# A change to a kernel

A Trainium2 kernel in raw Bass. Each change is traced through the code before it is run; then its result is given, and at the end why.

## The inputs

From the reference program:

~~~python
kernel_name = 'mk_prb_d1_jaxref_r8_66ae17'
_drawn_inputs = setup_inputs
def setup_inputs(seed: int=0):
    np.random.seed(seed)
    _w = jnp.asarray
    def _L0_attn_setup():
        import jax, jax.numpy as jnp
        import numpy as np
        HIDDEN = 256
        HEADS = 16
        HEAD_DIM = HIDDEN // HEADS
        NEG = -10000000000.0
        key = jax.random.key(seed)
        k1, k2, k3 = jax.random.split(key, 3)
        x = jax.random.normal(k1, (2, 256, HIDDEN), dtype=jnp.float32)
        w_qkv = jax.random.normal(k2, (HIDDEN, 3 * HIDDEN), dtype=jnp.float32) / np.sqrt(HIDDEN)
        w_out = jax.random.normal(k3, (HIDDEN, HIDDEN), dtype=jnp.float32) / np.sqrt(HIDDEN)
        return {'x': x, 'w_qkv': w_qkv, 'w_out': w_out}
    _L0_attn_in = _L0_attn_setup()
    def _L0_ffn_setup():
        import jax, jax.numpy as jnp
        import numpy as np
        BF16 = jnp.bfloat16
        E4M3 = jnp.float8_e4m3fn
        FEATURES = 256
        HIDDEN = 1024
        B, S = (4, 256)
        def _qdot(x, w, out_dtype=BF16):
            return jnp.dot(x.astype(E4M3), w.astype(E4M3), preferred_element_type=out_dtype)
        key = jax.random.key(seed)
        k1, k2, k3 = jax.random.split(key, 3)
        x = jax.random.normal(k1, (B, S, FEATURES), dtype=BF16)
        w_gating = jax.random.normal(k2, (2, FEATURES, HIDDEN), dtype=jnp.float32) / np.sqrt(FEATURES)
        w_linear = jax.random.normal(k3, (HIDDEN, FEATURES), dtype=jnp.float32) / np.sqrt(HIDDEN)
        return {'x': x, 'w_gating': w_gating, 'w_linear': w_linear}
    _L0_ffn_in = _L0_ffn_setup()
    _d = {'L0_attn_x': _L0_attn_in['x'], 'L0_attn_w_qkv': _L0_attn_in['w_qkv'], 'L0_attn_w_out': _L0_attn_in['w_out'], 'L0_ffn_w_gating': _L0_ffn_in['w_gating'], 'L0_ffn_w_linear': _L0_ffn_in['w_linear']}
    _x0 = _d['L0_attn_x']
    _d['L0_attn_x'] = jax.random.normal(jax.random.fold_in(jax.random.key(seed), 1), (16, 256, 256), dtype=_x0.dtype)
    del _x0
    return _d
def setup_inputs(seed=0):
    import zlib
    import numpy as np
    out = dict(_drawn_inputs(seed))
    spreads = {}
    factors = {}
    for name, (base, spread) in spreads.items():
        noise = np.random.default_rng([zlib.crc32(name.encode()), seed]).standard_normal(out[name].shape)
        drawn = base * np.exp(spread * noise) if base else spread * noise
        out[name] = jnp.asarray(drawn.astype(out[name].dtype))
    for name, factor in factors.items():
        out[name] = (out[name] * factor).astype(out[name].dtype)
    return out
~~~

## The kernel

This version passes the check below. Parts that the changes do not touch are left out, as marked.

~~~python
from contextlib import ExitStack
import concourse.bass as bass
from concourse import mybir
F32 = mybir.dt.float32
F32R = mybir.dt.float32r
BF16 = mybir.dt.bfloat16
FP8 = mybir.dt.float8e4
ALU = mybir.AluOpType
ACT = mybir.ActivationFunctionType
AXIS_X = mybir.AxisListType.X
P = 128
EPS = 1e-5
MASKED = -1e30
def attention_ffn(nc, x, w_qkv, w_out, w_gating, w_linear, out):
    B, S, D = x.shape
    H = 16
    DH = D // H
    HID = w_linear.shape[0]
    KD = D // P
    TILES = B * S // P
    CT = 4
    C = CT * P
    CHUNKS = TILES // CT
    J = HID // P
    QT = S // P
    HG = 4
    PAIRS = H // 2
    UNITS = 6
    NB = 4
    ROW = P // 2 - 1
    WARM_UP = 30
    Q_SCALE = DH ** -0.5
    QLO, QHI, KHI, KLO = range(4)
    x_tiles = x.rearrange("b (t p) d -> p (b t) d", p=P)
    out_tiles = out.rearrange("b (t p) d -> b p t d", p=P)
    xt_store = nc.dram_tensor("xt_store", (B, P, 2 * KD, S), F32, kind="Internal").ap()
    ctx = ExitStack()
    with ctx:
        def sb(name, shape, dt):
            return ctx.enter_context(nc.sbuf_tensor(name, shape, dt))
        def sem(name):
            return ctx.enter_context(nc.semaphore(name))
# ... lines 43 to 49 left out
        wg8 = sb("wg8", [P, 2, KD, HID], FP8)
        wl8 = sb("wl8", [P, J, D], FP8)
        xn = sb("xn", [P, CT, D], F32)
        xt_part = sb("xt_part", [P, 2, KD, C], F32R)
        def xt_home(c):
            return stack[NB - 1][:, 0:PAIRS // 2, :, :].rearrange("p (a k h) z s -> p a k (h z s)", a=2, k=KD) if c == 1 else xt_part
# ... lines 56 to 59 left out
        act8 = [sb("act8", [P, J, C], FP8), act_spare]
# ... lines 61 to 66 left out
        ident = sb("ident", [P, P], F32)
        zeros = sb("zeros", [2 * DH, S], F32)
        causal = sb("causal", [P, QT, P], BF16)
        masked = sb("masked", [P, 3, 512], BF16)
        xs = [sb(f"xs{i}", [P, 2, KD, S], F32R) for i in range(2)]
        qk_part = sb("qk_part", [P, 2, 4, S], F32R)
        v_aug = [sb(f"v_aug{i}", [P, QT, H, 2 * DH], F32) for i in range(3)]
        row_max = sb("row_max", [P, 2, QT, H], F32)
        neg_max = [sb(f"neg_max{i}", [PAIRS, S], F32R) for i in range(2)]
        qk_raw = w_raw[:, 1, :].rearrange("p (g a s) -> p g a s", g=2, a=2)
        y = [w_raw[:, 0, i * QT * D:(i + 1) * QT * D].rearrange("p (t d) -> p t d", t=QT) for i in range(2)]
        r_den = sb("r_den", [P, 2, 2, S // 32], F32)
        o_by_q = wg8[:, :, :, :].rearrange("p g k n -> p (g k n)").bitcast(F32).rearrange("p (u c n) -> p u c n", u=2, c=2)
        ot_raw = xn[:, 2:4, :]
        o_norm = xn[:, 0:2, :]
        ot_part = xt_part[:, :, :, 0:S]
        ps = ctx.enter_context(nc.psum_tensor("ps", [P, 8, 512], F32))
        max_ps, exp_ps, pv_ps, misc = ps[:, 0:3, :], ps[:, 3:5, :], ps[:, 5, :], ps[:, 6:8, :]
        gate_ps, up_ps = [max_ps[:, 0, :], max_ps[:, 1, :]], [max_ps[:, 2, :], pv_ps]
        down_ps = [exp_ps[:, 0, :], exp_ps[:, 1, :]]
        def xt_ps(c, k):
            return exp_ps[:, k, :] if c == 0 else misc[:, k, :]
        x0_in = [sem(f"x0_in{i}") for i in range(2)]
        x_in = [sem(f"x_in{i}") for i in range(CHUNKS - 1)]
        wg_in = [sem(f"wg_in{i}") for i in range(2)]
        wl_in, wq_in = sem("wl_in"), sem("wq_in")
        wg_cast = [sem(f"wg_cast{i}") for i in range(2)]
        wl_cast, wq_scaled, wq_hi_done, wq_split = sem("wl_cast"), sem("wq_scaled"), sem("wq_hi_done"), sem("wq_split")
# ... lines 95 to 109 left out
        neg_done = [sem(f"neg_done{i}") for i in range(2)]
# ... lines 111 to 113 left out
        pv_ready, o_by_q_done = sem("pv_ready"), sem("o_by_q_done")
        den_done, o_norm_done = sem("den_done"), sem("o_norm_done")
        ot_ready, ot_hi, ot_lo, ot_used = sem("ot_ready"), sem("ot_hi"), sem("ot_lo"), sem("ot_used")
        y_done = sem("y_done")
        y_stored = [sem(f"y_stored{i}") for i in range(2)]
        ot_lo_last, out_ready, y_last = sem("ot_lo_last"), sem("out_ready"), sem("y_last")
        def exp_banks(b, n):
            return max_ps[:, 0:2, :] if b == B - 1 and n in (2, 4) else exp_ps
        def pv_bank(b, c):
            return max_ps[:, 2, :] if b == B - 1 and c == 0 else pv_ps
        def maxt_bank(b, c):
            return misc[:, 1, :] if b == B - 1 else misc[:, 1 - c, :]
        def y_bank(b, t):
            return exp_ps[:, t, 0:D] if b == B - 1 else misc[:, 0, t * D:(t + 1) * D]
        def by_batch(b):
            return b < B - 2
        block = ctx.enter_context(nc.Block())
        def at(c, n):
            return isinstance(c, int) and c == n
        def by_head(w, which):
            return w.rearrange("p (g j u d) -> p g u d j", g=2, u=2, d=DH) if which < 2 else w
        def by_row(w, which):
            return w.rearrange("p (g u d j) -> p g u d j", g=2, u=2, d=DH) if which < 2 else w
        def settled(eng):
            eng.nop(nofuse=True)
        def has(b):
            return 0 <= b < B
        @block.sync
        def _(sp):
            def load_x(c, n, done):
                sp.dma_start(xres[:, c * CT:(c + n) * CT, :], x_tiles[:, c * CT:(c + n) * CT, :]).then_inc(done, 16)
            for i in range(2):
                half = slice(i * CT // 2, (i + 1) * CT // 2)
                sp.dma_start(xres[:, half, :], x_tiles[:, half, :]).then_inc(x0_in[i], 16)
            def load_wg(i):
                half = slice(i * HID // 2, (i + 1) * HID // 2)
                sp.dma_start(wg_raw[:, :, :, half].rearrange("p g k n -> p (g k) n"),
                             w_gating.rearrange("g (k p) n -> p (g k) n", p=P)[:, :, half]).then_inc(wg_in[i], 16)
            load_wg(0)
            load_x(1, 1, x_in[0])
# ... lines 154 to 157 left out
            def store_xt(c):
                sp.wait_ge(xt_lo, KD * (c + 1))
                for i in range(C // S):
                    sp.dma_start(xt_store[bass.ds(c * (C // S) + i, 1)].rearrange("b p k s -> (b p) k s"),
                                 xt_home(c)[:, :, :, i * S:(i + 1) * S].rearrange("p a k s -> p (a k) s").bitcast(F32)
                                 ).then_inc(xt_stored, 16)
# ... lines 164 to 167 left out
            for c in range(1, CHUNKS - 3):
# ... lines 169 to 175 left out
                sp.dma_start(stack[c - 1][3:P:4, :, :, :].rearrange("p j a s -> p (j a) s").bitcast(F32),
                             zeros[:, :].unsqueeze(1).broadcast_to([2 * DH, 2 * PAIRS, S])).then_inc(stack_zero, 16)
            sp.wait_ge(stack_zero, 16 * NB)
            for i in range(NB):
# ... lines 180 to 182 left out
            def load_xs(b):
                if b >= 2:
                    sp.wait_ge(v_ready, b - 1)
                if b == 2:
                    sp.wait_ge(xt_stored, 16 * B)
                sp.dma_start(xs[b % 2][:, :, :, :].rearrange("p a k s -> p (a k) s").bitcast(F32),
                             xt_store[b]).then_inc(xs_in[b % 2], 16)
            def fill_stack(b, g):
                sp.wait_ge(qk_lo[g], b + 1)
                if b >= NB:
                    sp.wait_ge(exp_ready, UNITS * (b - NB) + 3 * (g + 1))
                half = slice(4 * g, 4 * g + 4)
                for slot, parts in enumerate((slice(QHI, KLO), slice(QHI, KLO + 1, 2), slice(QLO, KLO, 2))):
                    sp.dma_start(stack[b % NB][slot:P:4, half, :, :].bitcast(F32),
                                 qk_part[:, g, parts, :].bitcast(F32)).then_inc(stacked[g], 16)
            def place_max(b, c):
                sp.wait_ge(neg_done[c], b + 1)
                sp.dma_start(stack[b % NB][ROW:P:64, 4 * c:4 * c + 4, 0, :].bitcast(F32),
                             neg_max[c][:, :].bitcast(F32)).then_inc(neg_in[c], 16)
            def store_y(b):
                if b == B - 1:
                    for t in range(QT):
                        sp.wait_ge(y_last, t + 1)
                        sp.dma_start(out_tiles[b][:, t, :], y[b % 2][:, t, :]).then_inc(y_stored[b % 2], 16)
                else:
                    sp.wait_ge(y_done, b + 1)
                    sp.dma_start(out_tiles[b], y[b % 2][:, :, :]).then_inc(y_stored[b % 2], 16)
# ... lines 210 to 238 left out
        def _(pool):
            chain = [0]
            def link(ins):
                chain[0] += 1
                ins.then_inc(const_step, 1)
                pool.wait_ge(const_step, chain[0])
# ... lines 245 to 251 left out
            def find_rstd(c):
                pool.wait_ge(stats_done, c + 1)
                settled(pool)
                nc.gpsimd.tensor_scalar(var_eps[:], mean_var[:, :, 1], EPS, None, ALU.add).then_inc(eps_added, 1)
                pool.wait_ge(eps_added, c + 1)
                nc.gpsimd.tensor_tensor(rstd[:], var_eps[:], minus_half[:], ALU.pow).then_inc(rstd_done, 1)
            nc.gpsimd.memset(zeros[:, :], 0.0).then_inc(v_ones, 1)
            nc.gpsimd.memset(v_aug[2][:, :, :, :], 1.0).then_inc(v_ones, 1)
            find_rstd(0)
            find_rstd(1)
            def add_ffn(c, i):
                pool.wait_ge(ffn_done, 2 * c + i + 1)
                t = c * CT + 2 * i
                nc.gpsimd.tensor_tensor(xres[:, t:t + 2, :], xres[:, t:t + 2, :], ffn[:, i], ALU.add).then_inc(residual_done, 1)
            def split_qk(b, g):
                pool.wait_ge(qk_hi[g], b + 1)
                nc.gpsimd.tensor_tensor(qk_part[:, g, QLO:KLO + 1:3, :], qk_raw[:, g, :, :], qk_part[:, g, QHI:KLO, :].bitcast(F32),
                                        ALU.subtract).then_inc(qk_lo[g], 1)
            for c in range(CHUNKS):
                if 1 <= c < CHUNKS - 1:
                    pool.wait_ge(xn_done, c + 2)
                if c == 1:
                    pool.wait_ge(wq_in, 32)
                    nc.gpsimd.tensor_scalar(w_raw[:, :, 0:D], w_raw[:, :, 0:D], Q_SCALE, None, ALU.mult).then_inc(wq_scaled, 1)
                if c >= 2:
                    add_ffn(c - 2, 1)
# ... lines 278 to 287 left out
            add_ffn(CHUNKS - 1, 0)
            add_ffn(CHUNKS - 1, 1)
            def mask(b, n):
                pool.wait_ge(exp_done, UNITS * b + n + 1)
                width = P if n % 3 == 0 else 2 * P
                diag = arena[:, n, :, :].rearrange("p e (h q) -> p (e h) q", q=width)[:, :, 0:P]
                nc.gpsimd.affine_select(diag, diag, pattern=[[0, 1024 // width], [1, P]], compare_op=ALU.is_ge, fill=0.0,
                                        base=0, channel_multiplier=-1).then_inc(p_masked[n // 3], 1)
            def split_ot(b, c):
                n = 2 if by_batch(b) else 1
                half = slice(c, c + n)
                pool.wait_ge(ot_hi, 2 * b + c + n)
                nc.gpsimd.tensor_tensor(ot_part[:, 1, half, :], ot_raw[:, half, :], ot_part[:, 0, half, :].bitcast(F32),
                                        ALU.subtract).then_inc(ot_lo, n)
            for s in range(B):
                if has(s - 2):
                    mask(s - 2, 5)
                if has(s - 3):
                    split_ot(s - 3, 0)
                if s >= 1 and has(s + 1):
                    split_qk(s + 1, 0)
                if has(s - 1):
                    mask(s - 1, 1)
                    mask(s - 1, 2)
                if s >= 1 and has(s + 1):
                    split_qk(s + 1, 1)
                if has(s - 1):
                    mask(s - 1, 3)
                    mask(s - 1, 4)
                if s < B - 1:
                    mask(s, 0)
            mask(B - 2, 5)
            split_ot(B - 3, 0)
            for n in range(3):
                mask(B - 1, n)
            split_ot(B - 2, 0)
            for n in range(3, UNITS):
                mask(B - 1, n)
            split_ot(B - 2, 1)
            split_ot(B - 1, 0)
        @block.vector
        def _(dve):
            def tile(c, i):
                return xres[:, bass.ds(c * CT + i, 1), :].rearrange("p a d -> p (a d)")
            def find_stats(c, i):
                if at(c, 0) and i % 2 == 0:
                    dve.wait_ge(x0_in[i // 2], 16)
                elif i == 0:
                    dve.wait_ge(x_in[c - 1], 16)
                ins = nc.vector.bn_stats(stats[:, i, :], tile(c, i))
                if i == CT - 1:
                    ins.then_inc(stats_step, 1)
            def aggregate(c):
                dve.wait_ge(stats_step, c + 1)
                settled(dve)
                for i in range(CT):
                    last = nc.vector.bn_aggr(mean_var[:, i, :], stats[:, i, :])
                last.then_inc(stats_done, 1)
            def normalize(c, i):
                if i == 0:
                    dve.wait_ge(rstd_done, c + 1)
                    if not at(c, 0):
                        dve.wait_ge(xt_ready, KD * c)
                ins = nc.vector.tensor_scalar(xn[:, i, :], tile(c, i), mean_var[:, i, 0:1], rstd[:, i:i + 1],
                                              ALU.subtract, ALU.mult)
                if i == CT - 1:
                    ins.then_inc(xn_done, 1)
            def split_xt(c, k):
                dve.wait_ge(xt_hi, KD * c + k + 1)
                nc.vector.tensor_tensor(xt_home(c)[:, 1, k, :], xt_ps(c, k), xt_home(c)[:, 0, k, :].bitcast(F32),
                                        ALU.subtract).then_inc(xt_lo, 1)
            for i in range(2):
                nc.vector.memset(v_aug[i][:, :, :, :], 1.0).then_inc(v_ones, 1)
            for i in range(CT):
                find_stats(0, i)
            aggregate(0)
            for i in range(CT):
                normalize(0, i)
            dve.wait_ge(wg_in[0], 16)
            for i in range(2):
                cols = slice(i * HID // 4, (i + 1) * HID // 4)
                nc.vector.tensor_copy(wg8[:, :, :, cols], wg_raw[:, :, :, cols], saturate=False).then_inc(wg_cast[0], 1)
            for i in range(CT):
                find_stats(1, i)
            def split_wq(i, k):
                cols = slice(i * D, (i + 1) * D)
                dve.wait_ge(wq_hi_done, KD * i + k + 1)
                nc.vector.tensor_tensor(by_row(wq_part[:, 1, k, cols], i), by_head(w_raw[:, k, cols], i),
                                        by_row(wq_part[:, 0, k, cols].bitcast(F32), i), ALU.subtract).then_inc(wq_split, 1)
            def activate(c, j):
                dve.wait_ge(gelu_done, J * c + j + 1)
                dve.wait_ge(up_ready, J * c + j + 1)
                if c >= 2 and j == 0:
                    dve.wait_ge(down_ready, 2 * (c - 1))
                nc.vector.tensor_tensor(act8[c % 2][:, j, :], up_ps[j % 2], gate[:, j % 2, :], ALU.mult, saturate=False).then_inc(act_done, 1)
            for c in range(CHUNKS):
                for j in range(J):
                    activate(c, j)
                    if c == 0:
                        if j == 0:
                            aggregate(1)
                        if j == 1:
                            half = slice(HID // 2, HID)
                            dve.wait_ge(wg_in[1], 16)
                            nc.vector.tensor_copy(wg8[:, 1, :, half], wg_raw[:, 1, :, half], saturate=False).then_inc(wg_cast[1], 1)
                        if j in (2, 3):
                            normalize(1, 2 * j - 4)
# ... lines 395 to 429 left out
                    if c < CHUNKS - 1 and j in (6, 7):
                        split_xt(c + 1, j - 6)
            def find_max(b, n):
                dve.wait_ge(max_ready, UNITS * b + n + 1)
                if n == 0 and b >= 2:
                    dve.wait_ge(maxt_ready[1], b - 1)
                heads, qt = (4, 0) if n % 3 == 0 else (2, 1)
                width = 512 // heads
                j0 = n // 3 * 4 + (n % 3 - 1) * 2 if qt else n // 3 * 4
                for u in range(2):
                    place = (2 * (UNITS * b + n) + u) % 3
                    for i in range(heads):
                        col = PAIRS * (n // 3) + 4 * u + j0 % 4 + i
                        last = nc.vector.tensor_tensor_reduce(
                            masked[:, place, i * width:(i + 1) * width], max_ps[:, place, i * width:(i + 1) * width],
                            causal[:, 1 - qt:2, :].rearrange("p a k -> p (a k)"), 1.0, -3e38,
                            ALU.add, ALU.max, row_max[:, b % 2, qt, col:col + 1])
                    last.then_inc(max_done, 1)
            def o_to_rows(b, c):
                dve.wait_ge(pv_ready, 2 * b + c + 1)
                if b >= 1:
                    dve.wait_ge(o_norm_done, 2 * b if by_batch(b - 1) else 2 * b - 1 + c)
                nc.vector.transpose(o_by_q[:, :, c, :], pv_bank(b, c).rearrange("p (u n) -> p u n", u=2)).then_inc(o_by_q_done, 1)
            def normalize_o(b, c):
                n = 2 if by_batch(b) else 1
                half = slice(c, c + n)
                done = 2 * b + c + n
                o = o_by_q[:, :, half, :].rearrange("p u c (k e) -> p u (c k) e", e=2 * DH)
                den = r_den[:, :, half, :].rearrange("p u c k -> p u (c k)")
                dve.wait_ge(o_by_q_done, done)
                nc.vector.reciprocal(den, o[:, :, :, DH]).then_inc(den_done, n)
                dve.wait_ge(den_done, done)
                nc.vector.tensor_tensor(o_norm[:, half, :].rearrange("p c (k u d) -> p u (c k) d", u=2, d=DH), o[:, :, :, 0:DH],
                                        den.unsqueeze(3).broadcast_to([P, 2, n * S // 32, DH]), ALU.mult).then_inc(o_norm_done, n)
                dve.wait_ge(o_norm_done, done)
                if b >= 1:
                    dve.wait_ge(ot_lo, done - 2)
                nc.vector.transpose(ot_raw[:, half, :].rearrange("p c s -> p (c s)"),
                                    o_norm[:, half, :].rearrange("p c s -> p (c s)")).then_inc(ot_ready, n)
            def add_x(b):
                dve.wait_ge(ot_used, 2 * b + 2)
                if b >= 2:
                    dve.wait_ge(y_stored[b % 2], 16 * (b // 2))
                nc.vector.tensor_tensor(y[b % 2][:, :, :], misc[:, 0, :].rearrange("p (t d) -> p t d", t=QT),
                                        xres[:, b * QT:(b + 1) * QT, :], ALU.add).then_inc(y_done, 1)
            for s in range(B):
                if has(s - 1):
                    find_max(s - 1, 5)
                if has(s - 2):
                    o_to_rows(s - 2, 0)
                if has(s):
                    find_max(s, 0)
                    find_max(s, 1)
                if has(s):
                    find_max(s, 2)
                if has(s - 2):
                    o_to_rows(s - 2, 1)
                if has(s):
                    find_max(s, 3)
                    find_max(s, 4)
                if has(s - 2):
                    normalize_o(s - 2, 0)
                if has(s - 3):
                    add_x(s - 3)
            find_max(B - 1, 5)
            o_to_rows(B - 2, 0)
            normalize_o(B - 2, 0)
            add_x(B - 3)
            o_to_rows(B - 2, 1)
            normalize_o(B - 2, 1)
            for c in range(2):
                o_to_rows(B - 1, c)
                normalize_o(B - 1, c)
            add_x(B - 2)
            dve.wait_ge(ot_hi, 2 * B)
            nc.vector.tensor_tensor(ot_part[:, 1, 1, :], ot_raw[:, 1, :], ot_part[:, 0, 1, :].bitcast(F32), ALU.subtract).then_inc(ot_lo_last, 1)
            dve.wait_ge(y_stored[1], 16 * (B // 2 - 1))
            for t in range(QT):
                dve.wait_ge(out_ready, t + 1)
                nc.vector.tensor_tensor(y[1][:, t, :], y_bank(B - 1, t), xres[:, (B - 1) * QT + t, :], ALU.add).then_inc(y_last, 1)
        @block.scalar
        def _(act):
            def cast_xt(c, k):
                act.wait_ge(xt_ready, KD * c + k + 1)
                nc.scalar.copy(x8[c % 2][:, k, :], xt_ps(c, k), saturate=False).then_inc(x8_done, 1)
            def round_xt(c, k):
                if c >= 2 and k == 0:
                    act.wait_ge(xt_stored, 16 * (C // S) * c)
                nc.scalar.copy(xt_home(c)[:, 0, k, :], xt_ps(c, k)).then_inc(xt_hi, 1)
            def gelu(c, j):
                act.wait_ge(gate_ready, J * c + j + 1)
                if c >= 1 or j >= 2:
                    act.wait_ge(act_done, J * c + j - 1)
                nc.scalar.activation(gate[:, j % 2, :], gate_ps[j % 2], ACT.Gelu_apprx_tanh).then_inc(gelu_done, 1)
            def copy_ffn(c, i):
                act.wait_ge(down_ready, 2 * c + i + 1)
                if c >= 1:
                    act.wait_ge(residual_done, 2 * c + i - 1)
                nc.scalar.copy(ffn[:, i], down_ps[i].rearrange("p (t d) -> p t d", t=2)).then_inc(ffn_done, 1)
            def round_wq(i, k):
                if i == k == 0:
                    act.wait_ge(wq_scaled, 1)
                cols = slice(i * D, (i + 1) * D)
                nc.scalar.copy(by_row(wq_part[:, 0, k, cols], i), by_head(w_raw[:, k, cols], i)).then_inc(wq_hi_done, 1)
            def copy_qk(b, g):
                act.wait_ge(qk_ready[g], b + 1)
                if b >= 1:
                    act.wait_ge(qk_lo[g], b)
                nc.scalar.copy(qk_raw[:, g, :, :], misc[:, 1, :].rearrange("p (a s) -> p a s", a=2)).then_inc(qk_copied[g], 1)
            def round_qk(b, g):
                act.wait_ge(qk_copied[g], b + 1)
                if b >= 1:
                    act.wait_ge(stacked[g], 48 * b)
                nc.scalar.copy(qk_part[:, g, QHI:KLO, :], qk_raw[:, g, :, :]).then_inc(qk_hi[g], 1)
            def evacuate_v(b):
                act.wait_ge(v_ready, b + 1)
                if b < 3:
                    act.wait_ge(v_ones, 3)
                else:
                    act.wait_ge(pv_ready, 2 * (b - 2))
                nc.scalar.copy(v_aug[b % 3][:, :, :, 0:DH], misc[:, 0, :].rearrange("p (t h d) -> p t h d", t=QT, h=H)).then_inc(v_done, 1)
            def negate_max(b, c):
                act.wait_ge(maxt_ready[c], b + 1)
                if b >= 1:
                    act.wait_ge(neg_in[c], 16 * b)
                nc.scalar.mul(neg_max[c][:, :], maxt_bank(b, c)[0:PAIRS, 0:S], -1.0).then_inc(neg_done[c], 1)
            def exponent(b, n):
                act.wait_ge(exp_ready, UNITS * b + n + 1)
                if b >= 1 and n % 3 == 0:
                    act.wait_ge(pv_ready, 2 * (b - 1) + n // 3 + 1)
                nc.scalar.activation(arena[:, n, :, :], exp_banks(b, n), ACT.Exp).then_inc(exp_done, 1)
            def round_ot(b, c):
                n = 2 if by_batch(b) else 1
                half = slice(c, c + n)
                act.wait_ge(ot_ready, 2 * b + c + n)
                if b == 0:
                    act.wait_ge(xt_stored, 16 * B)
                else:
                    act.wait_ge(ot_used, 2 * b + c + n - 2)
                nc.scalar.copy(ot_part[:, 0, half, :], ot_raw[:, half, :]).then_inc(ot_hi, n)
            act.wait_ge(consts, 1)
            nc.scalar.activation(gate[:, 0, 0:CT], ident[:, 0:CT], ACT.Gelu_apprx_tanh)
            for k in range(KD):
                cast_xt(0, k)
            for c in range(CHUNKS):
                for j in range(J):
                    gelu(c, j)
                    if c == 0 and j in (0, 3):
                        round_xt(0, j // 3)
                    if c == 0 and j in (1, 2):
                        half = slice(HID // 2, HID)
                        act.wait_ge(wg_in[1], 16)
                        nc.scalar.copy(wg8[:, 0, j - 1, half], wg_raw[:, 0, j - 1, half], saturate=False).then_inc(wg_cast[1], 1)
                    if c == 0 and j in (5, 6):
                        cast_xt(1, j - 5)
                    for i in {(0, 3): (0,), (0, 4): (1,), (0, 7): (2, 3)}.get((c, j), ()):
                        rows = slice(2 * i, 2 * i + 2)
                        act.wait_ge(wl_in, 16)
                        nc.scalar.copy(wl8[:, rows, :], wl_raw[:, rows, :], saturate=False).then_inc(wl_cast, 1)
                    if c == 1 and j in (0, 1):
                        round_xt(1, j)
# ... lines 591 to 649 left out
                if has(s - 1):
                    exponent(s - 1, 4)
                if has(s + 1):
                    round_qk(s + 1, 1)
                if has(s - 1):
                    exponent(s - 1, 5)
                if has(s + 2):
                    copy_qk(s + 2, 0)
                if s < B - 1:
                    exponent(s, 0)
                if has(s + 2):
                    round_qk(s + 2, 0)
            round_ot(B - 3, 0)
            exponent(B - 1, 0)
            negate_max(B - 1, 1)
            exponent(B - 1, 1)
            exponent(B - 1, 2)
            round_ot(B - 2, 0)
            for n in range(3, UNITS):
                exponent(B - 1, n)
            round_ot(B - 2, 1)
            for c in range(2):
                round_ot(B - 1, c)
        @block.tensor
        def _(pe):
            def transpose_x(c, k):
                if k == 0:
                    pe.wait_ge(xn_done, c + 1)
                if c >= 2:
                    pe.wait_ge(xt_lo, KD * (c - 1) + k + 1)
                for i in range(CT):
                    last = nc.tensor.transpose(xt_ps(c, k)[:, i * P:(i + 1) * P], xn[:, i, k * P:(k + 1) * P], ident[:])
                last.then_inc(xt_ready, 1)
            def keep_warm(n, bank):
                for i in range(n):
                    nc.tensor.transpose(bank[:, 0:P], ident[:], ident[:])
            def gate_and_up(c, j):
# ... lines 687 to 694 left out
                for k in range(KD):
                    last = nc.tensor.matmul(gate_ps[j % 2], wg8[:, 0, k, j * P:(j + 1) * P], x8[c % 2][:, k, :],
                                            start=(k == 0), stop=(k == KD - 1))
                last.then_inc(gate_ready, 1)
                if c >= 1 or j >= 2:
                    pe.wait_ge(act_done, J * c + j - 1)
                for k in range(KD):
                    last = nc.tensor.matmul(up_ps[j % 2], wg8[:, 1, k, j * P:(j + 1) * P], x8[c % 2][:, k, :],
                                            start=(k == 0), stop=(k == KD - 1))
                last.then_inc(up_ready, 1)
            def down(c, piece):
                i, t, second = piece // 4, piece // 2 % 2, piece % 2
# ... lines 707 to 717 left out
                if piece % 4 == 3:
                    last.then_inc(down_ready, 1)
            TERMS = [(a, z, kt) for a, z in ((0, 0), (0, 1), (1, 0)) for kt in range(KD)]
            def project_qk(b, u):
                if u == 0:
                    pe.wait_ge(xs_in[b % 2], 16 * (b // 2 + 1))
                for s in range(2):
                    col = s * D + u * P
                    for i, (a, z, kt) in enumerate(TERMS):
                        last = nc.tensor.matmul(misc[:, 1, s * S:(s + 1) * S], wq_part[:, a, kt, col:col + P],
                                                xs[b % 2][:, z, kt, :], start=(i == 0), stop=(i == len(TERMS) - 1))
                last.then_inc(qk_ready[u], 1)
            def project_v(b):
                for t in range(QT):
                    for i, (a, z, kt) in enumerate(TERMS):
                        last = nc.tensor.matmul(misc[:, 0, t * D:(t + 1) * D], xs[b % 2][:, z, kt, t * P:(t + 1) * P],
                                                wq_part[:, a, kt, 2 * D:3 * D], start=(i == 0), stop=(i == len(TERMS) - 1))
                last.then_inc(v_ready, 1)
# ... lines 736 to 769 left out
            def max_scores(b, n):
                unit = UNITS * b + n
                st = stack[b % NB]
                if n % 3 == 0:
                    pe.wait_ge(stacked[n // 3], 48 * (b + 1))
                if 2 * unit - 1 >= 1:
                    pe.wait_ge(max_done, 2 * unit - 1)
                heads, qt = (4, 0) if n % 3 == 0 else (2, 1)
                width = 512 // heads
                j0 = n // 3 * 4 + (n % 3 - 1) * 2 if qt else n // 3 * 4
                for i in range(heads):
                    for u in range(2):
                        rows = slice(64 * u, 64 * u + ROW)
                        last = nc.tensor.matmul(max_ps[:, (2 * unit + u) % 3, i * width:(i + 1) * width],
                                                st[rows, j0 + i, 0, qt * P:(qt + 1) * P], st[rows, j0 + i, 1, 0:width],
                                                start=True, stop=True)
                last.then_inc(max_ready, 1)
            def exp_scores(b, n):
                unit = UNITS * b + n
                st = stack[b % NB]
                if n % 3 == 0:
                    pe.wait_ge(neg_in[n // 3], 16 * (b + 1))
                if unit == 0:
                    pe.wait_ge(ffn_done, 2 * CHUNKS)
                if b == B - 1 and n in (2, 4):
                    pe.wait_ge(max_done, 2 * UNITS * B)
                    if n == 4:
                        pe.wait_ge(exp_done, unit - 1)
                elif b == B - 1 and n in (3, 5):
                    pe.wait_ge(exp_done, unit - 1)
                elif unit >= 1:
                    pe.wait_ge(exp_done, unit)
                heads, kt = (4, 1) if n % 3 == 0 else (2, 0)
                width = 512 // heads
                j0 = n // 3 * 4 if kt else n // 3 * 4 + (n % 3 - 1) * 2
                for i in range(heads):
                    for u in range(2):
                        rows = slice(64 * u, 64 * u + ROW + 1)
                        last = nc.tensor.matmul(exp_banks(b, n)[:, u, i * width:(i + 1) * width],
                                                st[rows, j0 + i, 1, kt * P:(kt + 1) * P], st[rows, j0 + i, 0, kt * P:S],
                                                start=True, stop=True)
                last.then_inc(exp_ready, 1)
            def times_v(b, c):
                va = v_aug[b % 3]
                pe.wait_ge(p_masked[c], 3 * (b + 1))
                if c == 0:
                    pe.wait_ge(v_done, b + 1)
                if b == B - 1:
                    pe.wait_ge(*((max_done, 2 * UNITS * B) if c == 0 else (o_by_q_done, 2 * b)))
                elif 2 * b + c >= 1:
                    pe.wait_ge(o_by_q_done, 2 * b + c)
                for u in range(2):
                    for kt in range(QT):
                        for i in range(HG):
                            if kt == 0:
                                cols = arena[:, 3 * c + 1 + i // 2, u, i % 2 * S:(i % 2 + 1) * S]
                            else:
                                cols = arena[:, 3 * c, u, i * P:(i + 1) * P]
                            last = nc.tensor.matmul(pv_bank(b, c)[32 * i:32 * i + 32, u * S + kt * P:(u + 1) * S],
                                                    va[:, kt, 2 * (HG * c + i) + u, :], cols,
                                                    start=(kt == 0), stop=(kt == QT - 1), tile_position=(0, 32 * i),
                                                    skip_group_check=True)
                last.then_inc(pv_ready, 1)
            def transpose_max(b, c):
                pe.wait_ge(max_done, 2 * UNITS * b + UNITS * (c + 1))
                for t in range(QT):
                    last = nc.tensor.transpose(maxt_bank(b, c)[0:PAIRS, t * P:(t + 1) * P],
                                               row_max[:, b % 2, t, PAIRS * c:PAIRS * (c + 1)], ident[:])
                last.then_inc(maxt_ready[c], 1)
            def project_out(b, c):
                if 2 * b + c < 2 * B - 1:
                    pe.wait_ge(ot_lo, 2 * b + c + 1)
                else:
                    pe.wait_ge(ot_lo_last, 1)
                for t in range(QT):
                    first = c == 0 and (t == 0 or b == B - 1)
                    for i, (a, z) in enumerate(((0, 0), (0, 1), (1, 0))):
                        last = nc.tensor.matmul(y_bank(b, t), ot_part[:, z, c, t * P:(t + 1) * P],
                                                wq_part[:, a, c, 3 * D:4 * D], start=(first and i == 0), stop=(c == 1 and i == 2),
                                                skip_group_check=True)
                    if b == B - 1 and c == 1:
                        last.then_inc(out_ready, 1)
                if not (b == B - 1 and c == 1):
                    last.then_inc(ot_used, 1)
            pe.wait_ge(gelu_done, J * CHUNKS)
            for n in range(4):
                max_scores(0, n)
                down(CHUNKS - 1, 2 * n)
                down(CHUNKS - 1, 2 * n + 1)
            pe.wait_ge(qk_copied[1], 2)
# ... lines 860 to 864 left out
            exp_scores(0, 0)
            pe.wait_ge(neg_done[0], 1)
            project_qk(2, 0)
            max_scores(1, 0)
# ... lines 869 to 875 left out
            exp_scores(0, 2)
            pe.wait_ge(neg_done[1], 1)
            project_v(2)
            max_scores(1, 3)
# ... lines 880 to 883 left out
            exp_scores(0, 4)
            pe.wait_ge(neg_done[0], 2)
            project_qk(3, 0)
            max_scores(1, 5)
            exp_scores(0, 5)
            times_v(0, 0)
            for s in range(2, B):
# ... lines 891 to 894 left out
                if has(s - 1):
                    pe.wait_ge(*((y_done, s - 3) if s >= 4 else (v_done, s + 1)))
                    transpose_max(s - 1, 1)
                if has(s + 1):
# ... lines 899 to 904 left out
                if has(s + 1):
                    pe.wait_ge(neg_done[1], s)
                    project_v(s + 1)
                if has(s - 1):
# ... lines 909 to 914 left out
                    exp_scores(s - 1, 3)
                if has(s):
                    max_scores(s, 3)
                    pe.wait_ge(qk_copied[1], min(s + 2, B))
                    transpose_max(s, 0)
                if has(s - 3):
                    pe.wait_ge(*((v_done, s + 2) if has(s + 1) else (neg_done[1], s) if has(s - 1) else (y_done, s - 3)))
                    project_out(s - 3, 0)
                if has(s - 1):
                    exp_scores(s - 1, 4)
                if has(s):
                    max_scores(s, 4)
                if has(s - 3):
                    project_out(s - 3, 1)
                if has(s + 2):
                    pe.wait_ge(neg_done[0], s + 1)
                    project_qk(s + 2, 0)
                if has(s - 1):
                    exp_scores(s - 1, 5)
                if has(s):
                    max_scores(s, 5)
                if has(s - 1):
                    times_v(s - 1, 0)
            exp_scores(B - 1, 0)
            pe.wait_ge(y_done, B - 3)
            project_out(B - 3, 0)
            pe.wait_ge(neg_done[0], B)
            transpose_max(B - 1, 1)
            project_out(B - 3, 1)
            exp_scores(B - 1, 1)
            exp_scores(B - 1, 2)
            times_v(B - 2, 1)
            for n in range(3, UNITS):
                exp_scores(B - 1, n)
            times_v(B - 1, 0)
            pe.wait_ge(y_done, B - 2)
            project_out(B - 2, 0)
            keep_warm(4, misc[:, 1, :])
            times_v(B - 1, 1)
            project_out(B - 2, 1)
            pe.wait_ge(exp_done, UNITS * B)
            project_out(B - 1, 0)
            keep_warm(12, misc[:, 1, :])
            project_out(B - 1, 1)
_INS = ["L0_attn_x", "L0_attn_w_qkv", "L0_attn_w_out", "L0_ffn_w_gating", "L0_ffn_w_linear"]
_OUTS = [((16, 256, 256), "float32")]
def kernel(**inputs):
    import numpy as _np
    import concourse.bacc as _bacc
    from concourse import mybir as _mybir
    from concourse.bass_utils import run_bass_kernel_spmd as _run
    nc = _bacc.Bacc("TRN2", target_bir_lowering=False, num_devices=1)
    arrays, args = {}, []
    for name in _INS:
        a = _np.ascontiguousarray(inputs[name])
        arrays[f"in_{name}_dram"] = a
        args.append(nc.dram_tensor(f"in_{name}_dram", a.shape, _mybir.dt.from_np(a.dtype), kind="ExternalInput").ap())
    for i, (shape, dtype) in enumerate(_OUTS):
        dt = _mybir.dt.from_np(_np.dtype(dtype))
        args.append(nc.dram_tensor(f"out_{i}_dram", shape, dt, kind="ExternalOutput").ap())
# ... lines 975 to 979 left out
~~~

## The check

Each version is built for the chip and then run in the instruction-level simulator with its race detector on. The run must end, and the outputs must be finite and agree with the reference within bounds. A version can fail by a data race, a semaphore race, a deadlock, NaN or inf, wrong values, a read of memory that it has not written, or a refusal by the build. The simulator fills memory that was never written with NaN and refuses most reads of bytes that still belong to an earlier tile.

## Change 1, to the kernel above

~~~diff
--- before.py
+++ after.py
@@ -76,10 +76,11 @@
         qk_raw = w_raw[:, 1, :].rearrange("p (g a s) -> p g a s", g=2, a=2)
         y = [w_raw[:, 0, i * QT * D:(i + 1) * QT * D].rearrange("p (t d) -> p t d", t=QT) for i in range(2)]
         r_den = sb("r_den", [P, 2, 2, S // 32], F32)
-        o_by_q = wg8[:, :, :, :].rearrange("p g k n -> p (g k n)").bitcast(F32).rearrange("p (u c n) -> p u c n", u=2, c=2)
+        o_by_q = [t.bitcast(F32).rearrange("p (u c n) -> p u c n", u=2, c=2)
+                  for t in (wg8[:, :, :, :].rearrange("p g k n -> p (g k n)"), act8[0][:, :, :].rearrange("p j t -> p (j t)"))]
         ot_raw = xn[:, 2:4, :]
         o_norm = xn[:, 0:2, :]
-        ot_part = xt_part[:, :, :, 0:S]
+        ot_part = [xt_part[:, :, :, i * S:(i + 1) * S] for i in range(2)]
         ps = ctx.enter_context(nc.psum_tensor("ps", [P, 8, 512], F32))
         max_ps, exp_ps, pv_ps, misc = ps[:, 0:3, :], ps[:, 3:5, :], ps[:, 5, :], ps[:, 6:8, :]
         gate_ps, up_ps = [max_ps[:, 0, :], max_ps[:, 1, :]], [max_ps[:, 2, :], pv_ps]
@@ -124,9 +125,9 @@
         def maxt_bank(b, c):
             return misc[:, 1, :] if b == B - 1 else misc[:, 1 - c, :]
         def y_bank(b, t):
-            return exp_ps[:, t, 0:D] if b == B - 1 else misc[:, 0, t * D:(t + 1) * D]
+            return exp_ps[:, t, 0:D] if b == B - 1 else misc[:, int(b == B - 2), t * D:(t + 1) * D]
         def by_batch(b):
-            return b < B - 2
+            return b < B - 1
         block = ctx.enter_context(nc.Block())
         def at(c, n):
             return isinstance(c, int) and c == n
@@ -297,7 +298,7 @@
                 n = 2 if by_batch(b) else 1
                 half = slice(c, c + n)
                 pool.wait_ge(ot_hi, 2 * b + c + n)
-                nc.gpsimd.tensor_tensor(ot_part[:, 1, half, :], ot_raw[:, half, :], ot_part[:, 0, half, :].bitcast(F32),
+                nc.gpsimd.tensor_tensor(ot_part[b % 2][:, 1, half, :], ot_raw[:, half, :], ot_part[b % 2][:, 0, half, :].bitcast(F32),
                                         ALU.subtract).then_inc(ot_lo, n)
             for s in range(B):
                 if has(s - 2):
@@ -317,13 +318,12 @@
                 if s < B - 1:
                     mask(s, 0)
             mask(B - 2, 5)
-            split_ot(B - 3, 0)
             for n in range(3):
                 mask(B - 1, n)
-            split_ot(B - 2, 0)
+            split_ot(B - 3, 0)
             for n in range(3, UNITS):
                 mask(B - 1, n)
-            split_ot(B - 2, 1)
+            split_ot(B - 2, 0)
             split_ot(B - 1, 0)
         @block.vector
         def _(dve):
@@ -447,14 +447,14 @@
                     last.then_inc(max_done, 1)
             def o_to_rows(b, c):
                 dve.wait_ge(pv_ready, 2 * b + c + 1)
-                if b >= 1:
-                    dve.wait_ge(o_norm_done, 2 * b if by_batch(b - 1) else 2 * b - 1 + c)
-                nc.vector.transpose(o_by_q[:, :, c, :], pv_bank(b, c).rearrange("p (u n) -> p u n", u=2)).then_inc(o_by_q_done, 1)
+                if b >= 2:
+                    dve.wait_ge(o_norm_done, 2 * b - 2)
+                nc.vector.transpose(o_by_q[b % 2][:, :, c, :], pv_bank(b, c).rearrange("p (u n) -> p u n", u=2)).then_inc(o_by_q_done, 1)
             def normalize_o(b, c):
                 n = 2 if by_batch(b) else 1
                 half = slice(c, c + n)
                 done = 2 * b + c + n
-                o = o_by_q[:, :, half, :].rearrange("p u c (k e) -> p u (c k) e", e=2 * DH)
+                o = o_by_q[b % 2][:, :, half, :].rearrange("p u c (k e) -> p u (c k) e", e=2 * DH)
                 den = r_den[:, :, half, :].rearrange("p u c k -> p u (c k)")
                 dve.wait_ge(o_by_q_done, done)
                 nc.vector.reciprocal(den, o[:, :, :, DH]).then_inc(den_done, n)
@@ -470,7 +470,7 @@
                 dve.wait_ge(ot_used, 2 * b + 2)
                 if b >= 2:
                     dve.wait_ge(y_stored[b % 2], 16 * (b // 2))
-                nc.vector.tensor_tensor(y[b % 2][:, :, :], misc[:, 0, :].rearrange("p (t d) -> p t d", t=QT),
+                nc.vector.tensor_tensor(y[b % 2][:, :, :], misc[:, int(b == B - 2), :].rearrange("p (t d) -> p t d", t=QT),
                                         xres[:, b * QT:(b + 1) * QT, :], ALU.add).then_inc(y_done, 1)
             for s in range(B):
                 if has(s - 1):
@@ -487,22 +487,23 @@
                 if has(s):
                     find_max(s, 3)
                     find_max(s, 4)
+                if s == B - 1:
+                    find_max(s, 5)
+                    o_to_rows(s - 1, 0)
                 if has(s - 2):
                     normalize_o(s - 2, 0)
-                if has(s - 3):
+                if has(s - 3) and s < B - 1:
                     add_x(s - 3)
-            find_max(B - 1, 5)
-            o_to_rows(B - 2, 0)
+            o_to_rows(B - 2, 1)
+            add_x(B - 4)
             normalize_o(B - 2, 0)
-            add_x(B - 3)
-            o_to_rows(B - 2, 1)
-            normalize_o(B - 2, 1)
             for c in range(2):
                 o_to_rows(B - 1, c)
                 normalize_o(B - 1, c)
+            add_x(B - 3)
+            dve.wait_ge(ot_hi, 2 * B)
+            nc.vector.tensor_tensor(ot_part[1][:, 1, 1, :], ot_raw[:, 1, :], ot_part[1][:, 0, 1, :].bitcast(F32), ALU.subtract).then_inc(ot_lo_last, 1)
             add_x(B - 2)
-            dve.wait_ge(ot_hi, 2 * B)
-            nc.vector.tensor_tensor(ot_part[:, 1, 1, :], ot_raw[:, 1, :], ot_part[:, 0, 1, :].bitcast(F32), ALU.subtract).then_inc(ot_lo_last, 1)
             dve.wait_ge(y_stored[1], 16 * (B // 2 - 1))
             for t in range(QT):
                 dve.wait_ge(out_ready, t + 1)
@@ -562,11 +563,11 @@
                 n = 2 if by_batch(b) else 1
                 half = slice(c, c + n)
                 act.wait_ge(ot_ready, 2 * b + c + n)
-                if b == 0:
+                if b < 2:
                     act.wait_ge(xt_stored, 16 * B)
                 else:
-                    act.wait_ge(ot_used, 2 * b + c + n - 2)
-                nc.scalar.copy(ot_part[:, 0, half, :], ot_raw[:, half, :]).then_inc(ot_hi, n)
+                    act.wait_ge(ot_used, 2 * b + c + n - 4)
+                nc.scalar.copy(ot_part[b % 2][:, 0, half, :], ot_raw[:, half, :]).then_inc(ot_hi, n)
             act.wait_ge(consts, 1)
             nc.scalar.activation(gate[:, 0, 0:CT], ident[:, 0:CT], ACT.Gelu_apprx_tanh)
             for k in range(KD):
@@ -659,15 +660,14 @@
                     exponent(s, 0)
                 if has(s + 2):
                     round_qk(s + 2, 0)
-            round_ot(B - 3, 0)
             exponent(B - 1, 0)
             negate_max(B - 1, 1)
             exponent(B - 1, 1)
             exponent(B - 1, 2)
-            round_ot(B - 2, 0)
+            round_ot(B - 3, 0)
             for n in range(3, UNITS):
                 exponent(B - 1, n)
-            round_ot(B - 2, 1)
+            round_ot(B - 2, 0)
             for c in range(2):
                 round_ot(B - 1, c)
         @block.tensor
@@ -844,7 +844,7 @@
                 for t in range(QT):
                     first = c == 0 and (t == 0 or b == B - 1)
                     for i, (a, z) in enumerate(((0, 0), (0, 1), (1, 0))):
-                        last = nc.tensor.matmul(y_bank(b, t), ot_part[:, z, c, t * P:(t + 1) * P],
+                        last = nc.tensor.matmul(y_bank(b, t), ot_part[b % 2][:, z, c, t * P:(t + 1) * P],
                                                 wq_part[:, a, c, 3 * D:4 * D], start=(first and i == 0), stop=(c == 1 and i == 2),
                                                 skip_group_check=True)
                     if b == B - 1 and c == 1:
@@ -924,7 +924,7 @@
                     exp_scores(s - 1, 4)
                 if has(s):
                     max_scores(s, 4)
-                if has(s - 3):
+                if has(s - 3) and s < B - 1:
                     project_out(s - 3, 1)
                 if has(s + 2):
                     pe.wait_ge(neg_done[0], s + 1)
@@ -936,25 +936,25 @@
                 if has(s - 1):
                     times_v(s - 1, 0)
             exp_scores(B - 1, 0)
-            pe.wait_ge(y_done, B - 3)
-            project_out(B - 3, 0)
             pe.wait_ge(neg_done[0], B)
             transpose_max(B - 1, 1)
-            project_out(B - 3, 1)
             exp_scores(B - 1, 1)
             exp_scores(B - 1, 2)
             times_v(B - 2, 1)
+            project_out(B - 4, 1)
             for n in range(3, UNITS):
                 exp_scores(B - 1, n)
             times_v(B - 1, 0)
-            pe.wait_ge(y_done, B - 2)
-            project_out(B - 2, 0)
-            keep_warm(4, misc[:, 1, :])
+            pe.wait_ge(y_done, B - 3)
+            project_out(B - 3, 0)
             times_v(B - 1, 1)
-            project_out(B - 2, 1)
+            project_out(B - 3, 1)
+            pe.wait_ge(neg_done[1], B)
+            for c in range(2):
+                project_out(B - 2, c)
             pe.wait_ge(exp_done, UNITS * B)
             project_out(B - 1, 0)
-            keep_warm(12, misc[:, 1, :])
+            keep_warm(8, max_ps[:, 0, :])
             project_out(B - 1, 1)
 _INS = ["L0_attn_x", "L0_attn_w_qkv", "L0_attn_w_out", "L0_ffn_w_gating", "L0_ffn_w_linear"]
 _OUTS = [((16, 256, 256), "float32")]
~~~

### Trace

1. Hunks in order.
- `o_by_q` becomes two views, on wg8 and on act8[0]. `ot_part` becomes two views, xt_part columns 0:256 and 256:512.
- `y_bank` and `add_x` put batch 14 in `misc[:,1]` (bank 7). `by_batch` now holds through batch 14.
- Pool: `split_ot` picks by parity. The tail runs split(13) after mask(15,2), then split(14) after mask(15,5).
- DVE: `o_to_rows` waits o_norm_done 2b-2 from b=2. find_max(15,5) and o_to_rows(14,0) move into trip 15, add_x(12) leaves it, and the tail is reordered.
- ACT: `round_ot` waits ot_used two batches back; its tail calls move.
- PE: project_out(12,1) leaves trip 15. The tail is reordered, keep_warm(4) goes, and keep_warm(12) on bank 7 becomes keep_warm(8) on bank 0.

2. Sizes. wg8 holds 2*2*1024 = 4096 fp8 bytes per partition, or 1024 fp32, which is 2*2*256. act8[0] holds 8*512 = 4096 bytes, the same. xt_part has C = 512 columns, so S:2S fits. No allocation grows. Both new views are whole or plain slices of SBUF tensors, and dim 0 still carries the partitions.

3. Is act8[0] free when batch 1 writes it? Even chunks use it, last chunk 6, read by `down`, whose body is partly left out. o_to_rows(1,0) waits `pv_ready, 3`, incremented by PE after every down call in program order. The Trainium skill's TensorE page says matmuls complete in order, so those readers are finished. Each transpose writes all of [u, c, n], so normalize_o reads only bytes written under this name. Other aliases in the left-out declarations cannot be ruled on.

4. Reuse of o_by_q. After batch b, o_norm_done is 2b+2. o_to_rows(2) waits 2, which is batch 0 finished; o_to_rows(9) waits 16, batch 7; o_to_rows(15) waits 28, batch 13. Each is the last reader of that parity. The shared r_den and o_norm are still touched only inside normalize_o, which runs serially on DVE with its den_done and o_norm_done waits.

5. Reuse of ot_part. Batches 0 and 1 both wait `xt_stored, 16 * B`, so both column halves are drained. For b=2, n=2, the wait is ot_used 2: project_out(0,1) gives 2. For b=9 it is 16, given by project_out(7,1). For b=14 it is 26, project_out(12,1). For b=15, c=0 gives 27 (project_out(13,0)) and c=1 gives 28 (project_out(13,1)). Pool writes the low part after ot_hi, hence after the same reads.

6. Does the DVE write of `ot_part[1][:, 1, 1, :]` race project_out(13,1)? The preceding add_x(13) waits ot_used 28, and `dve.wait_ge(ot_hi, 2 * B)` also orders it through round_ot(15,1). Parity 1 is right for batch 15; ot_lo_last then releases project_out(15,1).

7. ot_raw with the new n. normalize_o(14,0) has done=30 and waits ot_lo 28, given by split_ot(13). normalize_o(15,0) waits 29, met only by split_ot(14) taking 28 to 30; normalize_o(15,1) waits 30. split_ot(15,0) waits ot_hi 31 and makes ot_lo 31, which project_out(15,0) needs. Removing `split_ot(B-2, 1)` and `round_ot(B-2, 1)` matches n=2 for batch 14.

8. Bank 6. project_out(12,0) in trip 15 follows a wait for neg_done[1] 15, so the reader of transpose_max(14,1) is done; y_done 12 was waited earlier in the trip. Between project_out(12,0) and (12,1), PE writes bank 7, exp banks, bank 2 or lower, and bank 5, never bank 6, so the has_written bits survive. project_out(13,0) follows y_done 13, which is add_x(12). times_v(15,1) between 13,0 and 13,1 goes to bank 5. Nothing writes bank 6 afterward, so add_x(13) is safe.

9. Bank 7. Does project_out(14) overwrite the maxima of batch 15? transpose_max(15,1) follows neg_done[0] 16, and project_out(14) follows `pe.wait_ge(neg_done[1], B)`, so ACT's negate_max(15,1) has read. Both t halves share the bank: start is set only for c=0, t=0, i=0, clearing the bank's bits; t=1 overwrites on clear bits, and c=1 follows immediately. add_x(14) waits ot_used 30 and reads the same `int(b == B - 2)` bank. Later PE work uses banks 3, 4 and 0, so no bank collision.

10. keep_warm(8) on bank 0. Its last user is exp_scores(15,4), read by exponent(15,4). `exp_done, UNITS * B` = 96 comes before project_out(15,0), hence before keep_warm. pv_bank(15,0) is bank 2, untouched.

11. Deadlock, trip 15. DVE reaches find_max(15,5) after 15,4; max_scores(15,5) needs max_done 189, given by find_max(15,4). o_to_rows(14,0) needs pv_ready 29 from times_v(14,0), which needs o_by_q_done 28 (o_to_rows(13,1), already issued) and three masks of batch 14 (mask 0 in trip 14, 1 and 2 in 15). No PE work ahead of it needs normalize_o(13). That call then needs ot_lo 26 from split_ot(12), first half of Pool's trip 15.

12. Deadlock, tail.
- transpose_max(15,1) needs max_done 192, issued before o_to_rows(14,0). times_v(14,1) needs o_by_q_done 29. project_out(12,1) needs ot_lo 26.
- round_ot(13) sits before exponent(15,3): it needs ot_ready 28 from normalize_o(13) and ot_used 24, both ahead.
- exponent(15,3) needs pv_ready 30. exp_scores(15,5) needs exp_done 94, given by exponent(15,3).
- add_x(12) needs ot_used 26 and y_stored[0] 96, six stores for 0..10.
- normalize_o(14,0) needs split_ot(13), behind mask(15,2), with exp_done 93.
- times_v(15,1) needs o_by_q_done 30 from o_to_rows(14,1), and add_x(12) frees project_out(13,0). project_out(13,1) feeds round_ot(15,1), then ot_hi 32 and add_x(13). The chain ends.

13. The SP loop is left out. exp_scores(15,0) needs place_max(15,0), and project_out(12,1) now stands behind it. A store_y(12) placed ahead of that place_max would close a cycle; no printed line shows such an order. place_max(15,1) has a similar relation to store_y(13), also unseen.

14. y buffers: add_x(13) waits y_stored[1] 96, add_x(14) waits y_stored[0] 112, the final write waits y_stored[1] 112, seven odd stores 1..13. y_done rises in batch order 13, 14, 15, as store_y expects.

15. Weighing: every printed reuse closes. The riskiest access is project_out(14) into bank 7, closed by `pe.wait_ge(neg_done[1], B)`; next is the parity reuse of ot_part, closed by the `- 4` wait. The remaining exposure is the unseen SP order against the delayed add_x(12), and unseen aliases. The forecast is that the version should pass.

Verdict before the run: it passes the check (chance of passing: 83 in 100).

### Result

The version passed the check. It also gave the right result on a Trainium2 chip.

## Why change 1 passed

A near version deadlocked:

~~~text
DeadlockException: Deadlock detected!
simulate(): machine quiescent with 41 timeline(s) still parked — deadlock:
  Core 0: DVE waits for an instruction of its own.
  Core 0: DVE is stuck at I-1990 (StreamTranspose, kernel.py:451): o_norm_done (Sem170) is 26 and must be >= 28. 
~~~

From that version to this one:

~~~diff
--- before.py
+++ after.py
@@ -77,5 +77,6 @@
         y = [w_raw[:, 0, i * QT * D:(i + 1) * QT * D].rearrange("p (t d) -> p t d", t=QT) for i in range(2)]
         r_den = sb("r_den", [P, 2, 2, S // 32], F32)
-        o_by_q = wg8[:, :, :, :].rearrange("p g k n -> p (g k n)").bitcast(F32).rearrange("p (u c n) -> p u c n", u=2, c=2)
+        o_by_q = [t.bitcast(F32).rearrange("p (u c n) -> p u c n", u=2, c=2)
+                  for t in (wg8[:, :, :, :].rearrange("p g k n -> p (g k n)"), act8[0][:, :, :].rearrange("p j t -> p (j t)"))]
         ot_raw = xn[:, 2:4, :]
         o_norm = xn[:, 0:2, :]
@@ -447,12 +448,12 @@
             def o_to_rows(b, c):
                 dve.wait_ge(pv_ready, 2 * b + c + 1)
-                if b >= 1:
-                    dve.wait_ge(o_norm_done, 2 * b if by_batch(b - 1) else 2 * b - 1 + c)
-                nc.vector.transpose(o_by_q[:, :, c, :], pv_bank(b, c).rearrange("p (u n) -> p u n", u=2)).then_inc(o_by_q_done, 1)
+                if b >= 2:
+                    dve.wait_ge(o_norm_done, 2 * b - 2)
+                nc.vector.transpose(o_by_q[b % 2][:, :, c, :], pv_bank(b, c).rearrange("p (u n) -> p u n", u=2)).then_inc(o_by_q_done, 1)
             def normalize_o(b, c):
                 n = 2 if by_batch(b) else 1
                 half = slice(c, c + n)
                 done = 2 * b + c + n
-                o = o_by_q[:, :, half, :].rearrange("p u c (k e) -> p u (c k) e", e=2 * DH)
+                o = o_by_q[b % 2][:, :, half, :].rearrange("p u c (k e) -> p u (c k) e", e=2 * DH)
                 den = r_den[:, :, half, :].rearrange("p u c k -> p u (c k)")
                 dve.wait_ge(o_by_q_done, done)
~~~

The tightest place is the order on DVE. In trip s = 15 the change runs `o_to_rows(s - 1, 0)` before `normalize_o(s - 2, 0)`, so batch 14 is transposed while batch 13 still waits to be normalized.

The near version keeps one `o_by_q` and the wait `2 * b if by_batch(b - 1)`. For b = 14 that is o_norm_done 28, which only `normalize_o(13, 0)` gives, and that call stands behind the wait on DVE. Batch 12 left the count at 26. The message says the same: StreamTranspose stuck, o_norm_done "is 26 and must be >= 28", DVE waiting for an instruction of its own. That the stuck transpose is batch 14, c = 0 is likely; the numbers fit it.

Here `o_by_q[b % 2]` alternates between wg8 and act8[0], and the wait is `2 * b - 2`, 26 for b = 14, already met by batch 12, the last reader of that parity. Batch 13's rows lie in the other buffer. Lowering the wait with a single buffer would overwrite batch 13's unread rows (not run).

In the kernel before change 1 the same wait was harmless, because `o_to_rows(B - 2, 0)` came after the loop, behind `normalize_o(13, 0)`. The deciding rule comes from the code: a wait must not need an increment issued later on its own in-order queue. The message confirms it.

The trace in hindsight. The forecast was right. Step 4 decided it with "Each is the last reader of that parity", and step 3 closed the new buffer's earlier use. Step 11 lists pv_ready 29 for o_to_rows(14,0), but neither it nor step 12 tests that call's o_norm_done wait, 26, against normalize_o(13), which now stands behind it; step 4's formula covers it only implicitly. The recounted values 189, 94, 192, 93, 96 and 112 agree with the code. Step 13 rested on the left-out SP order and step 3 on left-out aliases. The pass settles that the SP order does not deadlock; the right result on the chip raised no sign of a harmful alias.

To carry over. When a consumer-side instruction is moved ahead of the previous batch's stage on the same in-order engine, recompute its reuse wait and check that the increment it needs is issued before it. A second buffer helps only if indexing and wait both step back one more batch.
